# A change to a kernel

A Trainium2 kernel in raw Bass. Each change is traced through the code before it is run; then its result is given, and at the end why.

## The inputs

From the reference program:

~~~python
kernel_name = 'mk_lm_tower_d1_tok_ids1024_r4_2e9097'
~~~

The reference program's inputs, by name, type and shape:

~~~text
x: int32 [8, 512]
L0_tok_freqs: float32 [18]
L0_tok_W: float32 [256, 36]
L0_tok_b: float32 [256]
L0_tok_pad_embed: float32 [256]
L0_attn_w_qkv: float32 [768, 256]
L0_attn_w_out: float32 [256, 256]
L0_ffn_W_fc: float32 [1024, 256]
L0_ffn_ln_w: float32 [1024]
L0_ffn_ln_b: float32 [1024]
L0_ffn_W_proj: float32 [256, 1024]
~~~

## The kernel

This version passes the check below. Parts that the changes do not touch are left out, as marked.

~~~python
import concourse.bass as bass
from concourse import mybir
from contextlib import ExitStack
F32 = mybir.dt.float32
BF16 = mybir.dt.bfloat16
F16 = mybir.dt.float16
I32 = mybir.dt.int32
ALU = mybir.AluOpType
ACT = mybir.ActivationFunctionType
AX = mybir.AxisListType
P = 128
NSEQ, TILES = 8, 4
SEQ = TILES * P
D, HID = 256, 1024
HEADS, HD = 16, 16
GROUPS, GH = 4, 4
KD = D // P
HC = HID // P
NFREQ = 18
FEAT = 2 * NFREQ + 2
NT = NSEQ * TILES
TICKS = 11
SLOTS = 6
ROWS = SLOTS * HD
MROWS = 3
LOOP = (2, 5)
LN_EPS = 1e-5
EPS = 1e-6
TWO_PI = 6.283185307179586
MAGIC = 1.5 * 2.0 ** 23
NEG = -1.0e30
PI_A = round(TWO_PI * 2 ** 9) / 2 ** 9
PI_B = round((TWO_PI - PI_A) * 2 ** 27) / 2 ** 27
PI_C = TWO_PI - PI_A - PI_B
MAX_CHUNKS = [(0, 0, 4), (1, 0, 2), (1, 2, 2)] + [(2, h, 1) for h in range(GH)] + [(3, h, 1) for h in range(GH)]
SCORE_CHUNKS = [(0, h, 1) for h in range(GH)] + [(1, h, 1) for h in range(GH)] + [(2, 0, 2), (2, 2, 2), (3, 0, 4)]
LAST_CHUNK = [3, 7, 9, 10]
P_OFF = [0, 4 * SEQ, 4 * SEQ + 4 * 384, 4 * SEQ + 4 * 384 + 4 * 256]
P_LEN = 4 * (512 + 384 + 256 + 128)
ZT_TICK = {0: 0, 1: 1, 2: 2, 3: 3, 5: 4, 6: 5, 7: 6, 8: 7}
BANK_ORDER = ([(0, n) for n in ("down0", "attn", "attnT0", "attnT1", "proj0", "proj1")]
              + [(1, n) for n in ("down1", "attn", "gamma", "xT0", "xT1")]
              + [(2, n) for n in ("attn", "bias")]
              + [(3, n) for n in ("zT0", "zT1", "zT2", "zT3", "attn", "zT4", "zT5", "zT6", "zT7")])
def within(s, lo, hi):
    return lo <= s <= hi if isinstance(s, int) else lo < hi
def early(s):
    return isinstance(s, int) and s < 0
def at_most(n, most):
    return min(n, most) if isinstance(n, int) else n
def bank_present(s, g, name):
    if name in ("gamma", "bias"):
        return s == 0
    if name == "attn":
        return (1 <= s <= NSEQ) if g == 0 else (0 <= s < NSEQ)
    if name.startswith("down"):
        return 2 <= s <= NSEQ + 1
    return 1 <= s <= NSEQ
def bank_use(s, g, name):
    at = s if isinstance(s, int) else LOOP[0]
    n = sum(bank_present(x, gg, nm) for x in range(at) for gg, nm in BANK_ORDER)
    n += sum(bank_present(at, gg, nm) for gg, nm in BANK_ORDER[:BANK_ORDER.index((g, name))])
    if isinstance(s, int):
        return n
    each = sum(bank_present(LOOP[0], gg, nm) for gg, nm in BANK_ORDER)
    return s * each + (n - LOOP[0] * each)
def score_fill(s, g):
    if isinstance(s, int):
        return TICKS * min(max(4 * s + g, 0), NT) + 2 * TILES * min(max(s - 1 + (g > 2), 0), NSEQ)
    return (TICKS * 4 + 2 * TILES) * s + (TICKS * g + 2 * TILES * (-1 + (g > 2)))
def score_fill_at(s, g):
    return score_fill(s, g) + (2 * TILES if g == 2 and within(s, 1, NSEQ) else 0)
def layer_program(nc, x, freqs, tokw, tokb, tokpad, wqkv, wout, wfc, wproj, lnw, lnw_row, lnb,
                  rope_cos, rope_sin, ident_d, ident_d_b, tri_d, out):
    with ExitStack() as ctx:
        def sb(name, shape, dt):
            return ctx.enter_context(nc.sbuf_tensor(name, shape, dt))
        def pb(name):
            return ctx.enter_context(nc.psum_tensor(name, [P, 512], F32))
        def sem(name):
            return ctx.enter_context(nc.semaphore(name))
        feat_scr = nc.dram_tensor("feat_scr", [NSEQ, TILES, FEAT, P], F32, kind="Internal").ap()
        part_scr = nc.dram_tensor("part_scr", [NSEQ, 3, 4, P, SEQ], BF16, kind="Internal").ap()
        v_scr = nc.dram_tensor("v_scr", [NSEQ, P, TILES, HEADS, 2 * HD], F32, kind="Internal").ap()
        resid = sb("resid", [P, NSEQ, TILES, D], F32)
# ... lines 86 to 91 left out
        gelu = sb("gelu", [P, TILES, HID], F32)
        y_hi = sb("y_hi", [P, HC, SEQ], F16)
        y_lo = sb("y_lo", [P, HC, SEQ], F16)
        y_sb = sb("y_sb", [P, SEQ], F32)
        w_qkv = sb("w_qkv", [P, KD, 3 * D], F32)
        w_out = sb("w_out", [P, KD, D], F32)
        w_up = sb("w_up", [P, KD, HID], F16)
        w_down = sb("w_down", [P, HC, D], F16)
# ... lines 100 to 107 left out
        xn_t = sb("xn_t", [P, D], F32)
# ... lines 109 to 118 left out
        attn = sb("attn", [P, TILES, D], F32)
        attn_t = sb("attn_t", [P, KD, SEQ], F32)
# ... lines 121 to 123 left out
        out_sb = sb("out_sb", [P, 2, 2, D], F32)
# ... lines 125 to 131 left out
        lnw_c, lnb_c, lnw_s = sb("lnw_c", [P, HC], F32), sb("lnb_c", [P, HC], F32), sb("lnw_s", [P, HC], F32)
        w_max, w_rmax = sb("w_max", [P, 1], F32), sb("w_rmax", [P, 1], F32)
# ... lines 134 to 148 left out
        qk_bank = pb("qk_bank")
        out_bank = pb("out_bank")
        x_in, weights_in, w3_in = sem("x_in"), sem("weights_in"), sem("w3_in")
# ... lines 152 to 159 left out
        xnT_ps, xnT_sb, qk_ps, v_ps, v_kept = sem("xnT_ps"), sem("xnT_sb"), sem("qk_ps"), sem("v_ps"), sem("v_kept")
# ... lines 161 to 166 left out
        max_split, maxT_ps, maxT_sb = sem("max_split"), sem("maxT_ps"), sem("maxT_sb")
# ... lines 168 to 170 left out
        bank_full, bank_read = sem("bank_full"), sem("bank_read")
        ln2_hop, ln2_var, ln2_rstd, ln2_done = sem("ln2_hop"), sem("ln2_var"), sem("ln2_rstd"), sem("ln2_done")
        biased, x_hi_done = sem("biased"), sem("x_hi_done")
        ln3_hop, ln3_var, ln3_rstd, z_done = sem("ln3_hop"), sem("ln3_var"), sem("ln3_rstd"), sem("z_done")
        y_kept, y_hi_done, y_lo_done = sem("y_kept"), sem("y_hi_done"), sem("y_lo_done")
        stored = [sem("stored0"), sem("stored1")]
        def wait(eng, s, n):
            if not isinstance(n, int) or n > 0:
                eng.wait_ge(s, n)
        def apart(eng, passed):
            eng.sem_inc(passed, 1)
        def walk(eng, step):
            for s in range(-2, LOOP[0]):
                for g in range(4):
                    step(s, g)
            with eng.Fori(LOOP[0], LOOP[1]) as s:
                for g in range(4):
                    step(s, g)
            for s in range(LOOP[1], NSEQ + 2):
                for g in range(4):
                    step(s, g)
        def embed_bank(s, g):
            return pv_bank if early(s if g else s - 1) else qk_bank
        def ahead(s, g, lead):
            return (s, g + lead) if g + lead < 4 else (s + 1, g + lead - 4)
        block = ctx.enter_context(nc.Block())
        @block.sync
        def _(sp):
# ... lines 199 to 212 left out
            def step(s, g):
                T = 4 * s + g
# ... lines 215 to 244 left out
                    if within(q, 1, NSEQ):
                        sp.wait_ge(pv_done, 4 * T)
                    sp.dma_start(v_cur[:, r, :, :, :], v_scr[q, :, :, r * GH:(r + 1) * GH, :]).then_inc(v_in[r], 16)
                if g < 2 and within(s, 2, NSEQ + 1):
                    sp.wait_ge(bank_read, bank_use(s, g, f"down{g}") + 1)
                    sp.dma_start(out[s - 2, 2 * g:2 * g + 2].rearrange("t p d -> p t d"), out_sb[:, g, :, :]).then_inc(stored[g], 16)
            for i in range(2):
                sp.dma_start(feat_cur[0:FEAT, i, :], feat_scr[0, i]).then_inc(feat_in[i], 16)
            walk(sp, step)
# ... lines 254 to 256 left out
        def _(pool):
# ... lines 258 to 260 left out
            def pow_half(dst, src, var, rstd, n):
                pool.wait_ge(var, n)
                pool.tensor_tensor(dst, src, m_half[:, 0:dst.shape[1]], ALU.pow).then_inc(rstd, 1)
            def diagonal(s, g, kt, T):
                pool.wait_ge(score_read, score_fill_at(s, g) + LAST_CHUNK[kt] + 1)
                apart(pool, pool_passed)
                n = P * (TILES - kt)
                v = probs[:, P_OFF[kt]:P_OFF[kt] + GH * n].rearrange("p (h q) -> p h q", h=GH)[:, :, 0:P]
                pool.affine_select(out=v, in_=v, compare_op=ALU.is_ge, fill=0.0, base=0,
                                   pattern=[[0, GH], [1, P]], channel_multiplier=-1).then_inc(diag_done, 1)
            def step(s, g):
                T = 4 * s + g
# ... lines 273 to 283 left out
                    pow_half(rs1[:, :], ve1[:, :], ln1_var, ln1_rstd, n + 1)
                if score:
                    diagonal(s, g, 0, T)
                if tile:
                    pool.wait_ge(rope_terms, n)
                    wait(pool, qkT_ps, n - 1)
                    pool.tensor_tensor(roped[:, :], rope_a[:, :], rope_b[:, :], ALU.add).then_inc(rope_done, 1)
                if not early(s) and nxt:
                    pow_half(rs1[:, :], ve1[:, :], ln1_var, ln1_rstd, n + 1)
                if score:
                    diagonal(s, g, 1, T)
                if g == 1 and within(s, 1, NSEQ):
                    pool.wait_ge(ln2_done, 4 * s)
                    if isinstance(s, int) and s == 1:
                        pool.wait_ge(bank_read, bank_use(0, 2, "bias") + 1)
# ... lines 299 to 303 left out
                                       parts[1][:, :, g * P:(g + 1) * P], ALU.subtract).then_inc(part_c, 1)
                if score:
                    diagonal(s, g, 2, T)
            pow_half(rs1[:, :], ve1[:, :], ln1_var, ln1_rstd, 1)
            walk(pool, step)
        @block.scalar
        def _(act):
# ... lines 311 to 325 left out
            def exp_chunk(s, g, i, T):
                kt, h, nh = SCORE_CHUNKS[i]
                n = P * (TILES - kt)
                fill = score_fill_at(s, g) + i
                act.wait_ge(score_full, fill + 1)
                if i in (0, 4, 8, 10):
                    wait(act, pv_done, 4 * (T - 1) + kt + 1)
                a = P_OFF[kt] + h * n
                act.activation(probs[:, a:a + nh * n], score_bank[(g + i) % 2][:, 0:nh * n], ACT.Exp).then_inc(score_read, 1)
            def keep_residual(s, g, n):
                act.wait_ge(embedded, n)
                act.activation(resid[:, s + 2, g, :], embed_bank(s, g)[:, 0:D], ACT.Copy).then_inc(resid_kept, 1)
            def step(s, g):
                T = 4 * s + g
# ... lines 340 to 349 left out
                for t in range(TICKS):
# ... lines 351 to 357 left out
                        if within(mq if mr else mq - 1, 0, NSEQ):
                            act.wait_ge(rows_in[(mr - 1) % 4], 16 * ((mq if mr else mq - 1) + 1))
                        act.activation(max_rows[:, :], qk_bank[0:3 * GH * TILES, 0:P // 2].bitcast(BF16), ACT.Copy).then_inc(maxT_sb, 1)
                    if t == (2 if early(s) else 6) and nxt:
                        keep_residual(*ahead(s, g, 1), n + 1)
                    if t == 3 and within(s if g else s - 1, 0, NSEQ - 1):
                        act.wait_ge(pv_done, 4 * T)
                        act.activation(o_sb[:, :], pv_bank[:, :], ACT.Copy).then_inc(o_kept, 1)
                    if g == 0 and t in (6, 7) and outp:
                        act.wait_ge(bank_full, bank_use(s, g, f"attnT{t - 6}") + 1)
                        act.activation(attn_t[:, t - 6, :], out_bank[:, :], ACT.Copy).then_inc(bank_read, 1)
                    if g == 1 and t in (6, 8) and outp:
                        i = (t - 6) // 2
                        act.wait_ge(bank_full, bank_use(s, g, f"xT{i}") + 1)
                        act.activation(x_hi[:, 2 * i:2 * i + 2, :, :].rearrange("p a c n -> p (a c n)"), out_bank[:, :], ACT.Copy).then_inc(x_hi_done, 1)
                    if t == 5 and tile:
                        act.wait_ge(v_ps, n)
                        if g == 0:
                            wait(act, parts_out, 64 * (s + 2))
                        act.activation(v_stage[:, g, :, 0:HD], tile_bank[:, 0:D].rearrange("p (h e) -> p h e", e=HD), ACT.Copy).then_inc(v_kept, 1)
                    if g == 3 and t in ZT_TICK and outp:
                        c = ZT_TICK[t]
                        act.wait_ge(bank_full, bank_use(s, g, f"zT{c}") + 1)
                        wait(act, y_lo_done, HC * (s - 1) + c)
                        act.activation(y_sb[:, :], out_bank[:, :], ACT.Copy, scale=lnw_s[:, c:c + 1]).then_inc(bank_read, 1)
                    if t == 7 and tile:
                        act.wait_ge(qkT_ps, n)
                        act.activation(parts[0][:, :, g * P:(g + 1) * P], tile_bank[:, :].rearrange("p (c t) -> p c t", c=4), ACT.Copy).then_inc(part_a, 1)
            keep_residual(-2, 0, 1)
            walk(act, step)
        @block.vector
        def _(dve):
            def hop(sm, n, instruction):
                instruction.then_inc(sm, 1)
                dve.wait_ge(sm, n)
            def maximum_chunk(s, g, i, T):
                block_, h, nh = MAX_CHUNKS[i]
                n = P * (block_ + 1)
                use = TICKS * (T + 2) + i
                dve.wait_ge(max_full, use + 1)
                dve.tensor_reduce(out=neg_max[:, h:h + nh, block_], in_=max_bank[(g + i) % 2][:, 0:nh * n].rearrange("p (h k) -> p h k", h=nh),
                                  axis=AX.X, op=ALU.max, negate=True).then_inc(max_read, 1)
            def norm1_variance(s, g, n):
                dve.wait_ge(resid_kept, n)
                k = 2 * (n - 1)
                apart(dve, dve_passed)
                hop(ln1_hop, k + 1, dve.bn_stats(st1[:, :], resid[:, s + 2, g, :]))
                apart(dve, dve_passed)
                hop(ln1_hop, k + 2, dve.bn_aggr(mv1[:, :], st1[:, :]))
                dve.tensor_scalar(ve1[:, :], mv1[:, 1:2], LN_EPS, None, ALU.add).then_inc(ln1_var, 1)
            def norm1(s, g, n):
                dve.wait_ge(ln1_rstd, n)
                wait(dve, xnT_ps, n - 1)
                dve.tensor_scalar(xn[:, :], resid[:, s + 2, g, :], mv1[:, 0:1], rs1[:, :], ALU.subtract, ALU.mult).then_inc(ln1_done, 1)
            def step(s, g):
                T = 4 * s + g
# ... lines 414 to 444 left out
                    hop(bank_read, bank_use(0, 2, "bias") + 1, dve.tensor_copy(bias_row[:, :], out_bank[:, 0:D]))
                for t in range(TICKS):
                    if maxi and start + t < TICKS:
                        maximum_chunk(s, g, start + t, T)
                    if t == (2 if early(s) else 7) and nxt:
                        norm1_variance(*ahead(s, g, 1), n + 1)
                    if g == 0 and t == 0 and within(s, 2, NSEQ + 1) or g == 1 and t == 1 and within(s, 2, NSEQ + 1):
                        dve.wait_ge(bank_full, bank_use(s, g, f"down{g}") + 1)
                        dve.wait_ge(biased, s - 1)
                        if within(s, 3, NSEQ + 2):
                            dve.wait_ge(stored[g], 16 * (s - 2))
                        dve.scalar_tensor_tensor(out_sb[:, g, :, :], out_bank[:, :].rearrange("p (t d) -> p t d", t=2), w_max[:, :],
                                                 resid[:, s - 2, 2 * g:2 * g + 2, :], ALU.mult, ALU.add).then_inc(bank_read, 1)
                    if t == (5 if early(s) else 9) and nxt:
                        norm1(*ahead(s, g, 1), n + 1)
                    if t == 8 and tile:
                        dve.wait_ge(part_a, n)
                        wait(dve, part_c, n - 1)
                        hop(rest_done, n, dve.tensor_tensor(rest[:, :].rearrange("p (c t) -> p c t", c=4), tile_bank[:, :].rearrange("p (c t) -> p c t", c=4),
                                                            parts[0][:, :, g * P:(g + 1) * P], ALU.subtract))
                        dve.tensor_copy(parts[1][:, :, g * P:(g + 1) * P], rest[:, :].rearrange("p (c t) -> p c t", c=4)).then_inc(part_b, 1)
                    if t == 5 and within(s if g else s - 1, 0, NSEQ - 1):
                        pg = (g - 1) % 4
                        dve.wait_ge(bank_full, bank_use(s, g, "attn") + 1)
                        if g == 1:
                            wait(dve, bank_full, bank_use(s, 0, "attnT1") + 1 if not isinstance(s, int) or s >= 1 else 0)
                        o = out_bank[:, :].rearrange("p (t h e) -> p t h e", t=TILES, h=GH)
                        hop(den_hop, T, dve.reciprocal(r_den[:, :, :], o[:, :, :, HD]))
                        dve.tensor_tensor(attn[:, :, pg * 64:pg * 64 + 64].rearrange("p t (h e) -> p t h e", h=GH), o[:, :, :, 0:HD],
                                          r_den[:, :, :].unsqueeze(3).broadcast_to([P, TILES, GH, HD]), ALU.mult).then_inc(bank_read, 1)
                    if t in (0, 9) and within(s if t else s, 1, NSEQ) and (g == 0 and t == 9 or g == 1 and t == 0):
                        i = 0 if t else 1
                        dve.wait_ge(bank_full, bank_use(s, 0, f"proj{i}") + 1)
                        r2 = resid[:, s - 1, 2 * i:2 * i + 2, :]
                        dve.tensor_tensor(r2, out_bank[:, :].rearrange("p (t d) -> p t d", t=2), r2, ALU.add).then_inc(bank_read, 1)
                    if g == 1 and t == 1 and outp:
                        dve.wait_ge(bank_read, bank_use(s, 0, "proj1") + 1)
                        apart(dve, dve_passed)
                        for u in range(TILES):
                            dve.bn_stats(st2[:, u, :], resid[:, s - 1, u, :]).then_inc(ln2_hop, 1)
# ... lines 485 to 487 left out
                            dve.bn_aggr(mv2[:, u, :], st2[:, u, :]).then_inc(ln2_hop, 1)
                        dve.wait_ge(ln2_hop, 8 * s)
                        dve.tensor_scalar(ve2[:, :], mv2[:, :, 1], LN_EPS, None, ALU.add).then_inc(ln2_var, 1)
                    if g == 1 and t == 4 and outp:
                        dve.wait_ge(ln2_rstd, s)
                        for u in range(TILES):
                            dve.tensor_scalar(xn2[:, u, :], resid[:, s - 1, u, :], mv2[:, u, 0:1], rs2[:, u:u + 1], ALU.subtract, ALU.mult).then_inc(ln2_done, 1)
                    if g == 1 and t in (6, 8) and outp:
                        i = (t - 6) // 2
                        dve.wait_ge(x_hi_done, 2 * (s - 1) + i + 1)
                        dve.tensor_tensor(x_lo[:, 2 * i:2 * i + 2, :, :].rearrange("p a c n -> p (a c n)"), out_bank[:, :],
                                          x_hi[:, 2 * i:2 * i + 2, :, :].rearrange("p a c n -> p (a c n)"), ALU.subtract).then_inc(bank_read, 1)
                    if t == 4 and tile:
                        dve.wait_ge(qk_ps, n)
                        wait(dve, rope_done, n - 1)
                        if isinstance(n, int) and n == 1:
# ... lines 504 to 511 left out
                        u = t - 1
                        dve.wait_ge(ln3_rstd, s)
                        dve.tensor_scalar(gelu[:, u, :], gelu[:, u, :], mv3[:, u, 0:1], rs3[:, u:u + 1], ALU.subtract, ALU.mult).then_inc(z_done, 1)
                    if g == 3 and t in ZT_TICK and outp:
                        c = ZT_TICK[t]
                        k = bank_use(s, g, f"zT{c}") + 1
                        dve.wait_ge(bank_read, k)
                        hop(y_hi_done, HC * (s - 1) + c + 1, dve.tensor_copy(y_hi[:, c, :], y_sb[:, :]))
                        dve.tensor_tensor(y_lo[:, c, :], y_sb[:, :], y_hi[:, c, :], ALU.subtract).then_inc(y_lo_done, 1)
                if isinstance(s, int) and s == 0:
                    constants(g)
            def constants(g):
                if g == 0:
                    wf, wp = wfc_f.rearrange("p c n -> p (c n)"), wproj_f.rearrange("p c n -> p (c n)")
                    dve.tensor_reduce(out=abs_sum[:, 0:1], in_=wf, axis=AX.X, op=ALU.add, apply_absolute_value=True)
                    dve.tensor_reduce(out=abs_sum[:, 1:2], in_=wp, axis=AX.X, op=ALU.add, apply_absolute_value=True).then_inc(abs_done, 1)
                    hop(const_hop, 2, dve.tensor_reduce(out=w_max[:, :], in_=lnw_bc, axis=AX.X, op=ALU.max, apply_absolute_value=True))
                    hop(const_hop, 3, dve.tensor_scalar(w_max[:, :], w_max[:, :], 1e-30, None, ALU.max))
                    hop(const_hop, 4, dve.reciprocal(w_rmax[:, :], w_max[:, :]))
                    dve.tensor_scalar(lnw_s[:, :], lnw_c[:, :], w_rmax[:, :], None, ALU.mult)
                    dve.tensor_copy(lnb_wide, lnb_c[:, :].unsqueeze(2).broadcast_to([P, HC, P])).then_inc(down_ready, 1)
                if g == 1:
                    dve.wait_ge(bank_full, bank_use(0, 1, "gamma") + 1)
                    n_w = float(D * HID)
                    hop(const_hop, 5, dve.tensor_scalar(tau[:, :], out_bank[:, 0:2], 0.5 / n_w, 0.5 * EPS, ALU.mult, ALU.add))
                    hop(bank_read, bank_use(0, 1, "gamma") + 1, dve.tensor_scalar(ntau[:, :], out_bank[:, 0:2], -0.5 / n_w, -0.5 * EPS, ALU.mult, ALU.add))
                if g in (1, 2):
                    i = g - 1
                    w = (wfc_f, wproj_f)[i].rearrange("p c n -> p (c n)")
                    hop(const_hop, 6 + 2 * i, dve.tensor_scalar(below, w, ntau[:, i:i + 1], None, ALU.is_lt))
                    hop(const_hop, 7 + 2 * i, dve.scalar_tensor_tensor(w, w, tau[:, i:i + 1], below, ALU.is_gt, ALU.subtract))
                    dve.tensor_copy((w_up, w_down)[i][:, :, :].rearrange("p c n -> p (c n)"), w).then_inc(down_ready, 1)
            def angles():
                k = [0]
                def th(instruction):
                    k[0] += 1
                    hop(trig_hop, k[0], instruction)
# ... lines 549 to 583 left out
        def _(pe):
# ... lines 585 to 591 left out
            def bank(s, g, name):
                use = bank_use(s, g, name)
                wait(pe, bank_read, use)
                return use
            def maximum_chunk(s, g, i, T):
                block_, h, nh = MAX_CHUNKS[i]
                q, r = ahead(s, g, 2)
                n = P * (block_ + 1)
                use = TICKS * (T + 2) + i
                if i == 0:
                    pe.wait_ge(packs_in[r], 96 * (q + 1))
                    pe.wait_ge(thresholds, 2)
                wait(pe, max_read, use - 1)
                dst = max_bank[(g + i) % 2]
                for j in range(nh):
                    o = (h + j) * SEQ
                    pe.matmul(dst[:, j * n:(j + 1) * n], q_pack[0:ROWS, r, o + block_ * P:o + (block_ + 1) * P],
                              k_pack[0:ROWS, r, o:o + n], start=True, stop=False)
                    last = pe.matmul(dst[:, (j + 1) * n - P:(j + 1) * n], ident_b[:, :], tri[:, :], start=False, stop=True)
                last.then_inc(max_full, 1)
            def score_chunk(s, g, i, T):
                kt, h, nh = SCORE_CHUNKS[i]
                n = P * (TILES - kt)
                if i == 0:
                    pe.wait_ge(rows_in[g], 16 * (s + 1))
                wait(pe, score_read, score_fill_at(s, g) + i - 1)
                dst = score_bank[(g + i) % 2]
                for j in range(nh):
                    o = (h + j) * SEQ + kt * P
                    last = pe.matmul(dst[:, j * n:(j + 1) * n], k_pack[:, g, o:o + P], q_pack[:, g, o:o + n], start=True, stop=True)
                last.then_inc(score_full, 1)
            def values(s, g, kt, T):
                pe.wait_ge(diag_done, 4 * T + kt + 1)
                if kt == 0:
                    pe.wait_ge(v_in[g], 16 * (s + 1))
                    wait(pe, o_kept, T)
                n = P * (TILES - kt)
                for h in range(GH):
                    last = pe.matmul(pv_bank[32 * h:32 * h + 32, kt * P:SEQ], v_cur[:, g, kt, h, :],
                                     probs[:, P_OFF[kt] + h * n:P_OFF[kt] + (h + 1) * n], start=(kt == 0), stop=(kt == 3))
                last.then_inc(pv_done, 1)
# ... lines 633 to 642 left out
                        last = pe.matmul(score_bank[b % 2][:, :], x_part[:, u, c, :], w_up[:, c, half * 512:half * 512 + 512], start=(k == 0), stop=(k == 3))
                        k += 1
                last.then_inc(score_full, 1)
            def down_pair(s, g):
                use = bank(s, g, f"down{g}")
                pe.wait_ge(y_lo_done, HC * (s - 1))
                for j in range(2):
                    u = 2 * g + j
                    k = 0
                    for c in range(HC):
                        for y_part in (y_hi, y_lo):
                            last = pe.matmul(out_bank[:, j * D:(j + 1) * D], y_part[:, c, u * P:(u + 1) * P], w_down[:, c, :], start=(k == 0), stop=(k == 2 * HC - 1))
                            k += 1
                last.then_inc(bank_full, 1)
            def embed(s, g, n):
                pe.wait_ge(feat_in[g], 16 * (s + 3))
                if embed_bank(s, g) is qk_bank:
                    pe.wait_ge(rope_terms, n - 1)
                else:
                    wait(pe, resid_kept, n - 1)
                pe.matmul(embed_bank(s, g)[:, 0:D], feat_cur[:, g % 2, :], w_tok[:, :], start=True, stop=True).then_inc(embedded, 1)
            def step(s, g):
                T = 4 * s + g
# ... lines 666 to 680 left out
                for t in range(TICKS):
# ... lines 682 to 686 left out
                        values(ps_, pg, 2, T - 1)
                    if t == 2 and before:
                        values(ps_, pg, 3, T - 1)
                    if g == 0 and t == 0 and within(s, 2, NSEQ + 1) or g == 1 and t == 1 and within(s, 2, NSEQ + 1):
                        down_pair(s, g)
                    if t == 1 and tile:
                        pe.wait_ge(ln1_done, n)
                        wait(pe, rope_terms, n - 1)
# ... lines 695 to 703 left out
                        pe.transpose(qk_bank[0:3 * GH * TILES, 0:P // 2].bitcast(BF16), max_parts[:, :, :, :].rearrange("p a h t -> p (a h t)"), ident_b[:, :]).then_inc(maxT_ps, 1)
                    if t == (1 if early(s) else 6) and nxt:
                        embed(*ahead(s, g, 1), n + 1)
                    if t == 4 and before:
                        pe.wait_ge(o_kept, T)
                        bank(s, g, "attn")
                        for u in range(TILES):
                            last = pe.transpose(out_bank[:, u * P:(u + 1) * P], o_sb[:, u * P:(u + 1) * P], ident[:, :])
                        last.then_inc(bank_full, 1)
                    if t == 3 and tile:
                        pe.wait_ge(xnT_sb, n)
                        if isinstance(n, int) and n == 1:
                            pe.wait_ge(weights_in, 16 * 9)
                        if within(mq, 0, NSEQ - 1):
                            pe.wait_ge(maxT_sb, T + 2)
                        for c in range(KD):
                            last = pe.matmul(qk_bank[:, :], xn_t[:, c * P:(c + 1) * P], w_qkv[:, c, 0:2 * D], start=(c == 0), stop=(c == KD - 1))
                        last.then_inc(qk_ps, 1)
                    if t == 4 and tile:
                        wait(pe, rest_done, n - 1)
                        for c in range(KD):
                            last = pe.matmul(tile_bank[:, 0:D], xn_t[:, c * P:(c + 1) * P], w_qkv[:, c, 2 * D:3 * D], start=(c == 0), stop=(c == KD - 1))
                        last.then_inc(v_ps, 1)
                    if t == 6 and score:
                        values(s, g, 0, T)
                    if t == 10 and score:
                        values(s, g, 1, T)
                    if g == 0 and t in (6, 7) and outp:
                        c = t - 6
                        bank(s, g, f"attnT{c}")
                        for u in range(TILES):
                            last = pe.transpose(out_bank[:, u * P:(u + 1) * P], attn[:, u, c * P:(c + 1) * P], ident[:, :])
                        last.then_inc(bank_full, 1)
                    if g == 0 and t in (8, 10) and outp:
                        i = (t - 8) // 2
                        bank(s, g, f"proj{i}")
                        for j in range(2):
                            u = 2 * i + j
                            for c in range(KD):
                                last = pe.matmul(out_bank[:, j * D:(j + 1) * D], attn_t[:, c, u * P:(u + 1) * P], w_out[:, c, :], start=(c == 0), stop=(c == KD - 1))
                        last.then_inc(bank_full, 1)
                    if g == 1 and t in (6, 8) and outp:
                        i = (t - 6) // 2
                        if i == 0:
                            pe.wait_ge(ln2_done, 4 * s)
                        bank(s, g, f"xT{i}")
                        for j in range(2):
                            for c in range(KD):
                                last = pe.transpose(out_bank[:, (2 * j + c) * P:(2 * j + c + 1) * P], xn2[:, 2 * i + j, c * P:(c + 1) * P], ident[:, :])
                        last.then_inc(bank_full, 1)
                    if g == 3 and t in ZT_TICK and outp:
                        c = ZT_TICK[t]
                        if c == 0:
                            pe.wait_ge(z_done, 4 * s)
                        bank(s, g, f"zT{c}")
                        for u in range(TILES):
                            last = pe.transpose(out_bank[:, u * P:(u + 1) * P], gelu[:, u, c * P:(c + 1) * P], ident[:, :])
                        last.then_inc(bank_full, 1)
                    if t == 7 and tile:
                        pe.wait_ge(rope_done, n)
                        pe.wait_ge(v_kept, n)
                        for c in range(4):
# ... lines 766 to 780 left out
INPUTS = ["x", "freqs", "tokw", "tokb", "tokpad", "wqkv", "wout", "wfc", "wproj", "lnw", "lnw_row", "lnb",
          "rope_cos", "rope_sin", "ident", "ident_b", "tri"]
def kernel(x, L0_tok_freqs, L0_tok_W, L0_tok_b, L0_tok_pad_embed, L0_attn_w_qkv, L0_attn_w_out,
# ... lines 784 to 791 left out
    w_qkv = f(L0_attn_w_qkv)
# ... lines 793 to 798 left out
    def table(a, b):
        one = np.repeat(np.concatenate([a, b], axis=1), GH, axis=1)
        both = np.stack([one / np.float32(HD ** 0.5), one], axis=1)
        return lay(both.reshape(TILES, P, 2, 64).transpose(1, 0, 2, 3))
# ... lines 803 to 810 left out
    args = [nc.dram_tensor(f"in_{k}", arrays[k].shape, mybir.dt.from_np(arrays[k].dtype), kind="ExternalInput").ap() for k in INPUTS]
    out = nc.dram_tensor("out", (NSEQ, TILES, P, D), F32, kind="ExternalOutput").ap()
# ... lines 813 to 816 left out
~~~

## The check

Each version is built for the chip and then run in the instruction-level simulator with its race detector on. The run must end, and the outputs must be finite and agree with the reference within bounds. A version can fail by a data race, a semaphore race, a deadlock, NaN or inf, wrong values, a read of memory that it has not written, or a refusal by the build. The simulator fills memory that was never written with NaN and refuses most reads of bytes that still belong to an earlier tile.

## Change 1, to the kernel above

~~~diff
--- before.py
+++ after.py
@@ -37,11 +37,11 @@
 LAST_CHUNK = [3, 7, 9, 10]
 P_OFF = [0, 4 * SEQ, 4 * SEQ + 4 * 384, 4 * SEQ + 4 * 384 + 4 * 256]
 P_LEN = 4 * (512 + 384 + 256 + 128)
-ZT_TICK = {0: 0, 1: 1, 2: 2, 3: 3, 5: 4, 6: 5, 7: 6, 8: 7}
-BANK_ORDER = ([(0, n) for n in ("down0", "attn", "attnT0", "attnT1", "proj0", "proj1")]
-              + [(1, n) for n in ("down1", "attn", "gamma", "xT0", "xT1")]
-              + [(2, n) for n in ("attn", "bias")]
-              + [(3, n) for n in ("zT0", "zT1", "zT2", "zT3", "attn", "zT4", "zT5", "zT6", "zT7")])
+ZT_CHUNK = {(2, 7): 0, (2, 9): 1, (3, 0): 2, (3, 2): 3, (3, 3): 4, (3, 7): 5, (3, 8): 6, (3, 9): 7}
+BANK_ORDER = ([(0, n) for n in ("down0", "attn", "attnT0", "attnT1", "proj0")]
+              + [(1, n) for n in ("proj1", "attn", "gamma", "xT0", "xT1")]
+              + [(2, n) for n in ("down1", "attn", "bias", "zT0", "zT1")]
+              + [(3, n) for n in ("zT2", "zT3", "zT4", "attn", "zT5", "zT6", "zT7")])
 def within(s, lo, hi):
     return lo <= s <= hi if isinstance(s, int) else lo < hi
 def early(s):
@@ -92,7 +92,7 @@
         gelu = sb("gelu", [P, TILES, HID], F32)
         y_hi = sb("y_hi", [P, HC, SEQ], F16)
         y_lo = sb("y_lo", [P, HC, SEQ], F16)
-        y_sb = sb("y_sb", [P, SEQ], F32)
+        y_sb = sb("y_sb", [P, 2, SEQ], F32)
         w_qkv = sb("w_qkv", [P, KD, 3 * D], F32)
         w_out = sb("w_out", [P, KD, D], F32)
         w_up = sb("w_up", [P, KD, HID], F16)
@@ -172,7 +172,7 @@
         ln2_hop, ln2_var, ln2_rstd, ln2_done = sem("ln2_hop"), sem("ln2_var"), sem("ln2_rstd"), sem("ln2_done")
         biased, x_hi_done = sem("biased"), sem("x_hi_done")
         ln3_hop, ln3_var, ln3_rstd, z_done = sem("ln3_hop"), sem("ln3_var"), sem("ln3_rstd"), sem("z_done")
-        y_kept, y_hi_done, y_lo_done = sem("y_kept"), sem("y_hi_done"), sem("y_lo_done")
+        y_hi_done, y_lo_even, y_lo_odd = sem("y_hi_done"), sem("y_lo_even"), sem("y_lo_odd")
         stored = [sem("stored0"), sem("stored1")]
         def wait(eng, s, n):
             if not isinstance(n, int) or n > 0:
@@ -245,9 +245,10 @@
                     if within(q, 1, NSEQ):
                         sp.wait_ge(pv_done, 4 * T)
                     sp.dma_start(v_cur[:, r, :, :, :], v_scr[q, :, :, r * GH:(r + 1) * GH, :]).then_inc(v_in[r], 16)
-                if g < 2 and within(s, 2, NSEQ + 1):
-                    sp.wait_ge(bank_read, bank_use(s, g, f"down{g}") + 1)
-                    sp.dma_start(out[s - 2, 2 * g:2 * g + 2].rearrange("t p d -> p t d"), out_sb[:, g, :, :]).then_inc(stored[g], 16)
+                if g % 2 == 0 and within(s, 2, NSEQ + 1):
+                    i = g // 2
+                    sp.wait_ge(bank_read, bank_use(s, g, f"down{i}") + 1)
+                    sp.dma_start(out[s - 2, 2 * i:2 * i + 2].rearrange("t p d -> p t d"), out_sb[:, i, :, :]).then_inc(stored[i], 16)
             for i in range(2):
                 sp.dma_start(feat_cur[0:FEAT, i, :], feat_scr[0, i]).then_inc(feat_in[i], 16)
             walk(sp, step)
@@ -261,6 +262,10 @@
             def pow_half(dst, src, var, rstd, n):
                 pool.wait_ge(var, n)
                 pool.tensor_tensor(dst, src, m_half[:, 0:dst.shape[1]], ALU.pow).then_inc(rstd, 1)
+            def low_part(s, c):
+                if within(s, 1, NSEQ):
+                    pool.wait_ge(y_hi_done, HC * (s - 1) + c + 1)
+                    pool.tensor_tensor(y_lo[:, c, :], y_sb[:, 1, :], y_hi[:, c, :], ALU.subtract).then_inc(y_lo_odd, 1)
             def diagonal(s, g, kt, T):
                 pool.wait_ge(score_read, score_fill_at(s, g) + LAST_CHUNK[kt] + 1)
                 apart(pool, pool_passed)
@@ -284,6 +289,8 @@
                     pow_half(rs1[:, :], ve1[:, :], ln1_var, ln1_rstd, n + 1)
                 if score:
                     diagonal(s, g, 0, T)
+                if g == 3:
+                    low_part(s, 3)
                 if tile:
                     pool.wait_ge(rope_terms, n)
                     wait(pool, qkT_ps, n - 1)
@@ -292,6 +299,8 @@
                     pow_half(rs1[:, :], ve1[:, :], ln1_var, ln1_rstd, n + 1)
                 if score:
                     diagonal(s, g, 1, T)
+                if g == 3:
+                    low_part(s, 5)
                 if g == 1 and within(s, 1, NSEQ):
                     pool.wait_ge(ln2_done, 4 * s)
                     if isinstance(s, int) and s == 1:
@@ -304,6 +313,10 @@
                                        parts[1][:, :, g * P:(g + 1) * P], ALU.subtract).then_inc(part_c, 1)
                 if score:
                     diagonal(s, g, 2, T)
+                if g == 2:
+                    low_part(s, 1)
+                if g == 3:
+                    low_part(s, 7)
             pow_half(rs1[:, :], ve1[:, :], ln1_var, ln1_rstd, 1)
             walk(pool, step)
         @block.scalar
@@ -358,29 +371,29 @@
                         if within(mq if mr else mq - 1, 0, NSEQ):
                             act.wait_ge(rows_in[(mr - 1) % 4], 16 * ((mq if mr else mq - 1) + 1))
                         act.activation(max_rows[:, :], qk_bank[0:3 * GH * TILES, 0:P // 2].bitcast(BF16), ACT.Copy).then_inc(maxT_sb, 1)
-                    if t == (2 if early(s) else 6) and nxt:
+                    if t == (2 if early(s) else 7) and nxt:
                         keep_residual(*ahead(s, g, 1), n + 1)
                     if t == 3 and within(s if g else s - 1, 0, NSEQ - 1):
                         act.wait_ge(pv_done, 4 * T)
                         act.activation(o_sb[:, :], pv_bank[:, :], ACT.Copy).then_inc(o_kept, 1)
-                    if g == 0 and t in (6, 7) and outp:
-                        act.wait_ge(bank_full, bank_use(s, g, f"attnT{t - 6}") + 1)
-                        act.activation(attn_t[:, t - 6, :], out_bank[:, :], ACT.Copy).then_inc(bank_read, 1)
-                    if g == 1 and t in (6, 8) and outp:
-                        i = (t - 6) // 2
+                    if g == 0 and t in (8, 9) and outp:
+                        act.wait_ge(bank_full, bank_use(s, g, f"attnT{t - 8}") + 1)
+                        act.activation(attn_t[:, t - 8, :], out_bank[:, :], ACT.Copy).then_inc(bank_read, 1)
+                    if g == 1 and t in (8, 10) and outp:
+                        i = (t - 8) // 2
                         act.wait_ge(bank_full, bank_use(s, g, f"xT{i}") + 1)
                         act.activation(x_hi[:, 2 * i:2 * i + 2, :, :].rearrange("p a c n -> p (a c n)"), out_bank[:, :], ACT.Copy).then_inc(x_hi_done, 1)
-                    if t == 5 and tile:
+                    if t == 6 and tile:
                         act.wait_ge(v_ps, n)
                         if g == 0:
                             wait(act, parts_out, 64 * (s + 2))
                         act.activation(v_stage[:, g, :, 0:HD], tile_bank[:, 0:D].rearrange("p (h e) -> p h e", e=HD), ACT.Copy).then_inc(v_kept, 1)
-                    if g == 3 and t in ZT_TICK and outp:
-                        c = ZT_TICK[t]
+                    if (g, t) in ZT_CHUNK and outp:
+                        c = ZT_CHUNK[g, t]
                         act.wait_ge(bank_full, bank_use(s, g, f"zT{c}") + 1)
-                        wait(act, y_lo_done, HC * (s - 1) + c)
-                        act.activation(y_sb[:, :], out_bank[:, :], ACT.Copy, scale=lnw_s[:, c:c + 1]).then_inc(bank_read, 1)
-                    if t == 7 and tile:
+                        wait(act, y_lo_odd if c % 2 else y_lo_even, HC // 2 * (s - 1) + c // 2)
+                        act.activation(y_sb[:, c % 2, :], out_bank[:, :], ACT.Copy, scale=lnw_s[:, c:c + 1]).then_inc(bank_read, 1)
+                    if t == 9 and tile:
                         act.wait_ge(qkT_ps, n)
                         act.activation(parts[0][:, :, g * P:(g + 1) * P], tile_bank[:, :].rearrange("p (c t) -> p c t", c=4), ACT.Copy).then_inc(part_a, 1)
             keep_residual(-2, 0, 1)
@@ -446,39 +459,38 @@
                 for t in range(TICKS):
                     if maxi and start + t < TICKS:
                         maximum_chunk(s, g, start + t, T)
-                    if t == (2 if early(s) else 7) and nxt:
+                    if t == (2 if early(s) else 8) and nxt:
                         norm1_variance(*ahead(s, g, 1), n + 1)
-                    if g == 0 and t == 0 and within(s, 2, NSEQ + 1) or g == 1 and t == 1 and within(s, 2, NSEQ + 1):
-                        dve.wait_ge(bank_full, bank_use(s, g, f"down{g}") + 1)
+                    if g % 2 == 0 and t == 4 and within(s, 2, NSEQ + 1):
+                        i = g // 2
+                        dve.wait_ge(bank_full, bank_use(s, g, f"down{i}") + 1)
                         dve.wait_ge(biased, s - 1)
                         if within(s, 3, NSEQ + 2):
-                            dve.wait_ge(stored[g], 16 * (s - 2))
-                        dve.scalar_tensor_tensor(out_sb[:, g, :, :], out_bank[:, :].rearrange("p (t d) -> p t d", t=2), w_max[:, :],
-                                                 resid[:, s - 2, 2 * g:2 * g + 2, :], ALU.mult, ALU.add).then_inc(bank_read, 1)
-                    if t == (5 if early(s) else 9) and nxt:
+                            dve.wait_ge(stored[i], 16 * (s - 2))
+                        dve.scalar_tensor_tensor(out_sb[:, i, :, :], out_bank[:, :].rearrange("p (t d) -> p t d", t=2), w_max[:, :],
+                                                 resid[:, s - 2, 2 * i:2 * i + 2, :], ALU.mult, ALU.add).then_inc(bank_read, 1)
+                    if t == (6 if early(s) else 10) and nxt:
                         norm1(*ahead(s, g, 1), n + 1)
-                    if t == 8 and tile:
+                    if t == 10 and tile:
                         dve.wait_ge(part_a, n)
                         wait(dve, part_c, n - 1)
                         hop(rest_done, n, dve.tensor_tensor(rest[:, :].rearrange("p (c t) -> p c t", c=4), tile_bank[:, :].rearrange("p (c t) -> p c t", c=4),
                                                             parts[0][:, :, g * P:(g + 1) * P], ALU.subtract))
                         dve.tensor_copy(parts[1][:, :, g * P:(g + 1) * P], rest[:, :].rearrange("p (c t) -> p c t", c=4)).then_inc(part_b, 1)
-                    if t == 5 and within(s if g else s - 1, 0, NSEQ - 1):
+                    if t == 6 and within(s if g else s - 1, 0, NSEQ - 1):
                         pg = (g - 1) % 4
                         dve.wait_ge(bank_full, bank_use(s, g, "attn") + 1)
-                        if g == 1:
-                            wait(dve, bank_full, bank_use(s, 0, "attnT1") + 1 if not isinstance(s, int) or s >= 1 else 0)
                         o = out_bank[:, :].rearrange("p (t h e) -> p t h e", t=TILES, h=GH)
                         hop(den_hop, T, dve.reciprocal(r_den[:, :, :], o[:, :, :, HD]))
                         dve.tensor_tensor(attn[:, :, pg * 64:pg * 64 + 64].rearrange("p t (h e) -> p t h e", h=GH), o[:, :, :, 0:HD],
                                           r_den[:, :, :].unsqueeze(3).broadcast_to([P, TILES, GH, HD]), ALU.mult).then_inc(bank_read, 1)
-                    if t in (0, 9) and within(s if t else s, 1, NSEQ) and (g == 0 and t == 9 or g == 1 and t == 0):
-                        i = 0 if t else 1
-                        dve.wait_ge(bank_full, bank_use(s, 0, f"proj{i}") + 1)
+                    if g == 1 and t in (0, 2) and outp:
+                        i = t // 2
+                        dve.wait_ge(bank_full, bank_use(s, i, f"proj{i}") + 1)
                         r2 = resid[:, s - 1, 2 * i:2 * i + 2, :]
                         dve.tensor_tensor(r2, out_bank[:, :].rearrange("p (t d) -> p t d", t=2), r2, ALU.add).then_inc(bank_read, 1)
-                    if g == 1 and t == 1 and outp:
-                        dve.wait_ge(bank_read, bank_use(s, 0, "proj1") + 1)
+                    if g == 1 and t == 2 and outp:
+                        dve.wait_ge(bank_read, bank_use(s, 1, "proj1") + 1)
                         apart(dve, dve_passed)
                         for u in range(TILES):
                             dve.bn_stats(st2[:, u, :], resid[:, s - 1, u, :]).then_inc(ln2_hop, 1)
@@ -488,16 +500,16 @@
                             dve.bn_aggr(mv2[:, u, :], st2[:, u, :]).then_inc(ln2_hop, 1)
                         dve.wait_ge(ln2_hop, 8 * s)
                         dve.tensor_scalar(ve2[:, :], mv2[:, :, 1], LN_EPS, None, ALU.add).then_inc(ln2_var, 1)
-                    if g == 1 and t == 4 and outp:
+                    if g == 1 and t == 5 and outp:
                         dve.wait_ge(ln2_rstd, s)
                         for u in range(TILES):
                             dve.tensor_scalar(xn2[:, u, :], resid[:, s - 1, u, :], mv2[:, u, 0:1], rs2[:, u:u + 1], ALU.subtract, ALU.mult).then_inc(ln2_done, 1)
-                    if g == 1 and t in (6, 8) and outp:
-                        i = (t - 6) // 2
+                    if g == 1 and t in (8, 10) and outp:
+                        i = (t - 8) // 2
                         dve.wait_ge(x_hi_done, 2 * (s - 1) + i + 1)
                         dve.tensor_tensor(x_lo[:, 2 * i:2 * i + 2, :, :].rearrange("p a c n -> p (a c n)"), out_bank[:, :],
                                           x_hi[:, 2 * i:2 * i + 2, :, :].rearrange("p a c n -> p (a c n)"), ALU.subtract).then_inc(bank_read, 1)
-                    if t == 4 and tile:
+                    if t == 5 and tile:
                         dve.wait_ge(qk_ps, n)
                         wait(dve, rope_done, n - 1)
                         if isinstance(n, int) and n == 1:
@@ -512,12 +524,13 @@
                         u = t - 1
                         dve.wait_ge(ln3_rstd, s)
                         dve.tensor_scalar(gelu[:, u, :], gelu[:, u, :], mv3[:, u, 0:1], rs3[:, u:u + 1], ALU.subtract, ALU.mult).then_inc(z_done, 1)
-                    if g == 3 and t in ZT_TICK and outp:
-                        c = ZT_TICK[t]
-                        k = bank_use(s, g, f"zT{c}") + 1
-                        dve.wait_ge(bank_read, k)
-                        hop(y_hi_done, HC * (s - 1) + c + 1, dve.tensor_copy(y_hi[:, c, :], y_sb[:, :]))
-                        dve.tensor_tensor(y_lo[:, c, :], y_sb[:, :], y_hi[:, c, :], ALU.subtract).then_inc(y_lo_done, 1)
+                    if (g, t - 1) in ZT_CHUNK and outp:
+                        c = ZT_CHUNK[g, t - 1]
+                        dve.wait_ge(bank_read, bank_use(s, g, f"zT{c}") + 1)
+                        dve.tensor_copy(y_hi[:, c, :], y_sb[:, c % 2, :]).then_inc(y_hi_done, 1)
+                        if c % 2 == 0:
+                            dve.wait_ge(y_hi_done, HC * (s - 1) + c + 1)
+                            dve.tensor_tensor(y_lo[:, c, :], y_sb[:, 0, :], y_hi[:, c, :], ALU.subtract).then_inc(y_lo_even, 1)
                 if isinstance(s, int) and s == 0:
                     constants(g)
             def constants(g):
@@ -643,17 +656,18 @@
                         last = pe.matmul(score_bank[b % 2][:, :], x_part[:, u, c, :], w_up[:, c, half * 512:half * 512 + 512], start=(k == 0), stop=(k == 3))
                         k += 1
                 last.then_inc(score_full, 1)
-            def down_pair(s, g):
-                use = bank(s, g, f"down{g}")
-                pe.wait_ge(y_lo_done, HC * (s - 1))
-                for j in range(2):
-                    u = 2 * g + j
-                    k = 0
-                    for c in range(HC):
-                        for y_part in (y_hi, y_lo):
-                            last = pe.matmul(out_bank[:, j * D:(j + 1) * D], y_part[:, c, u * P:(u + 1) * P], w_down[:, c, :], start=(k == 0), stop=(k == 2 * HC - 1))
-                            k += 1
-                last.then_inc(bank_full, 1)
+            def down_piece(s, g, t):
+                i, u = g // 2, g + t // 2
+                if t == 0:
+                    bank(s, g, f"down{i}")
+                for c in range(t % 2 * HC // 2, (t % 2 + 1) * HC // 2):
+                    if g == 0 and t < 2:
+                        pe.wait_ge(y_lo_odd if c % 2 else y_lo_even, HC // 2 * (s - 2) + c // 2 + 1)
+                    for k, y_part in enumerate((y_hi, y_lo)):
+                        last = pe.matmul(out_bank[:, t // 2 * D:(t // 2 + 1) * D], y_part[:, c, u * P:(u + 1) * P], w_down[:, c, :],
+                                         start=(c + k == 0), stop=(c + k == HC))
+                if t == 3:
+                    last.then_inc(bank_full, 1)
             def embed(s, g, n):
                 pe.wait_ge(feat_in[g], 16 * (s + 3))
                 if embed_bank(s, g) is qk_bank:
@@ -687,8 +701,8 @@
                         values(ps_, pg, 2, T - 1)
                     if t == 2 and before:
                         values(ps_, pg, 3, T - 1)
-                    if g == 0 and t == 0 and within(s, 2, NSEQ + 1) or g == 1 and t == 1 and within(s, 2, NSEQ + 1):
-                        down_pair(s, g)
+                    if g % 2 == 0 and t < 4 and within(s, 2, NSEQ + 1):
+                        down_piece(s, g, t)
                     if t == 1 and tile:
                         pe.wait_ge(ln1_done, n)
                         wait(pe, rope_terms, n - 1)
@@ -704,22 +718,24 @@
                         pe.transpose(qk_bank[0:3 * GH * TILES, 0:P // 2].bitcast(BF16), max_parts[:, :, :, :].rearrange("p a h t -> p (a h t)"), ident_b[:, :]).then_inc(maxT_ps, 1)
                     if t == (1 if early(s) else 6) and nxt:
                         embed(*ahead(s, g, 1), n + 1)
-                    if t == 4 and before:
+                    if t == 5 and before:
                         pe.wait_ge(o_kept, T)
                         bank(s, g, "attn")
                         for u in range(TILES):
                             last = pe.transpose(out_bank[:, u * P:(u + 1) * P], o_sb[:, u * P:(u + 1) * P], ident[:, :])
                         last.then_inc(bank_full, 1)
-                    if t == 3 and tile:
-                        pe.wait_ge(xnT_sb, n)
-                        if isinstance(n, int) and n == 1:
-                            pe.wait_ge(weights_in, 16 * 9)
-                        if within(mq, 0, NSEQ - 1):
-                            pe.wait_ge(maxT_sb, T + 2)
-                        for c in range(KD):
-                            last = pe.matmul(qk_bank[:, :], xn_t[:, c * P:(c + 1) * P], w_qkv[:, c, 0:2 * D], start=(c == 0), stop=(c == KD - 1))
-                        last.then_inc(qk_ps, 1)
-                    if t == 4 and tile:
+                    if t in (3, 4) and tile:
+                        c = t - 3
+                        if c == 0:
+                            pe.wait_ge(xnT_sb, n)
+                            if isinstance(n, int) and n == 1:
+                                pe.wait_ge(weights_in, 16 * 9)
+                            if within(mq, 0, NSEQ - 1):
+                                pe.wait_ge(maxT_sb, T + 2)
+                        last = pe.matmul(qk_bank[:, :], xn_t[:, c * P:(c + 1) * P], w_qkv[:, c, 0:2 * D], start=(c == 0), stop=(c == KD - 1))
+                        if c == 1:
+                            last.then_inc(qk_ps, 1)
+                    if t == 5 and tile:
                         wait(pe, rest_done, n - 1)
                         for c in range(KD):
                             last = pe.matmul(tile_bank[:, 0:D], xn_t[:, c * P:(c + 1) * P], w_qkv[:, c, 2 * D:3 * D], start=(c == 0), stop=(c == KD - 1))
@@ -728,22 +744,22 @@
                         values(s, g, 0, T)
                     if t == 10 and score:
                         values(s, g, 1, T)
-                    if g == 0 and t in (6, 7) and outp:
-                        c = t - 6
+                    if g == 0 and t in (7, 8) and outp:
+                        c = t - 7
                         bank(s, g, f"attnT{c}")
                         for u in range(TILES):
                             last = pe.transpose(out_bank[:, u * P:(u + 1) * P], attn[:, u, c * P:(c + 1) * P], ident[:, :])
                         last.then_inc(bank_full, 1)
-                    if g == 0 and t in (8, 10) and outp:
-                        i = (t - 8) // 2
+                    if (g, t) in ((0, 10), (1, 1)) and outp:
+                        i = g
                         bank(s, g, f"proj{i}")
                         for j in range(2):
                             u = 2 * i + j
                             for c in range(KD):
                                 last = pe.matmul(out_bank[:, j * D:(j + 1) * D], attn_t[:, c, u * P:(u + 1) * P], w_out[:, c, :], start=(c == 0), stop=(c == KD - 1))
                         last.then_inc(bank_full, 1)
-                    if g == 1 and t in (6, 8) and outp:
-                        i = (t - 6) // 2
+                    if g == 1 and t in (7, 9) and outp:
+                        i = (t - 7) // 2
                         if i == 0:
                             pe.wait_ge(ln2_done, 4 * s)
                         bank(s, g, f"xT{i}")
@@ -751,15 +767,15 @@
                             for c in range(KD):
                                 last = pe.transpose(out_bank[:, (2 * j + c) * P:(2 * j + c + 1) * P], xn2[:, 2 * i + j, c * P:(c + 1) * P], ident[:, :])
                         last.then_inc(bank_full, 1)
-                    if g == 3 and t in ZT_TICK and outp:
-                        c = ZT_TICK[t]
+                    if (g, t) in ZT_CHUNK and outp:
+                        c = ZT_CHUNK[g, t]
                         if c == 0:
                             pe.wait_ge(z_done, 4 * s)
                         bank(s, g, f"zT{c}")
                         for u in range(TILES):
                             last = pe.transpose(out_bank[:, u * P:(u + 1) * P], gelu[:, u, c * P:(c + 1) * P], ident[:, :])
                         last.then_inc(bank_full, 1)
-                    if t == 7 and tile:
+                    if t == 8 and tile:
                         pe.wait_ge(rope_done, n)
                         pe.wait_ge(v_kept, n)
                         for c in range(4):
~~~

### Trace

1. Hunks in order.
   - `ZT_TICK` becomes `ZT_CHUNK` keyed by (g, t). `BANK_ORDER` moves proj1 to g 1, down1 to g 2 and zT0/zT1 to g 2.
   - `y_sb` becomes `[P, 2, SEQ]`. `y_lo_done` splits into `y_lo_even` and `y_lo_odd`; `y_kept` goes.
   - SP stores out at g 0 and 2.
   - Pool gains `low_part` for chunks 1, 3, 5, 7.
   - ACT moves the residual copy, attnT, xT, v, zT and `parts[0]` ticks.
   - DVE moves variance, down, norm1, rest, attn, proj, ln2, xn2, x_lo, rope and y. The attnT1 wait goes.
   - PE splits down into four pieces and qk into two, and moves attn, v, attnT, proj0, proj1, xT, zT and qkT.

2. Does the issue order on `out_bank` equal `BANK_ORDER`?
   - g 0: down0 t 0–3, attn t 5, attnT t 7 and 8, proj0 t 10.
   - g 1: proj1 t 1, attn t 5, xT t 7 and 9.
   - g 2: down1 t 0–3, attn t 5, zT0 t 7, zT1 t 9.
   - g 3: zT2 t 0, zT3 t 2, zT4 t 3, attn t 5, zT5–7 t 7–9.
   
   This matches the list. Gamma and bias exist at s 0 only; their PE lines are left out, but no down, xT or zT use exists at s 0. Counts: s = 2, 3, 4 have the same uses (down from 2), so the linear formula in `bank_use` holds. At s = 9 only down0 and down1 remain, and `walk` reaches s = 9, g = 2.

3. Is each bank use released before the next? PE calls `bank(...)` before every new use, and down calls it at t 0 only. No other `out_bank` writer falls between t 0 and t 3 at g 0 or g 2. The readers increment `bank_read` once each: DVE for down, attn, proj, gamma, bias and `x_lo`, ACT for attnT and zT. `x_hi` increments `x_hi_done`, and DVE waits on that before it reads. So two engines never share the bank at one time.

4. Down flags. `start=(c + k == 0)` holds at c 0, k 0 only; `stop=(c + k == HC)` at c 7, k 1 only. Pieces t 0/1 fill columns 0–255 and t 2/3 fill columns 256–511. The second start clears the bits of the whole bank, as the Trainium skill's PSUM page says, but not the data, and the first group has ended. Row tile `u = g + t // 2` gives 0, 0, 1, 1 and 2, 2, 3, 3, which is right.

5. Does down wait for its operands? At g 0, t 0 and t 1 the waits are `HC // 2 * (s - 2) + c // 2 + 1`. For s = 2: c 0 needs even ≥ 1, c 1 odd ≥ 1, c 6 even ≥ 4, c 7 odd ≥ 4. Sequence s-1 produces four on each. An odd `y_lo` follows `y_hi_done` ≥ 8(s-1)+c+1, so `y_hi` is covered too. Later pieces follow on the same PE queue. Closed.

6. Overwrites of y. Down1 reads all of `y_hi` and `y_lo` at (2, 0–3). The first new `y_hi[0]` waits for `bank_read` of zT0, which follows PE's zT0 transposes, and the TensorE page has matmuls complete in program order. Pool's `y_lo[1]` is behind `y_hi_done` in the same chain.

7. `y_sb` halves. ACT's chunk c waits on its parity's count 4(s-1)+c//2.
   - c 2 needs even 4(s-1)+1, which is chunk 0.
   - c 3 needs odd +1, which is chunk 1.
   - c 0 and c 1 need every earlier sequence.
   
   DVE's `y_hi` read of half 1 precedes Pool's subtract through `y_hi_done`, so `y_lo_odd` covers both readers. For half 0 DVE waits on `y_hi_done` before the subtract that raises `y_lo_even`. Each of the three semaphores has one incrementing engine.

8. Pool legality: `low_part` reads fp32 and fp16 in SBUF and writes fp16, with no PSUM. Shapes are all [128, 512]. `part_c` on Pool already mixes fp32 with the `parts` dtype. The growth is 2 KiB per partition; the total cannot be formed since buffers are left out.

9. Can Pool's new waits close a cycle? At g 3 Pool runs, in the printed lines, diagonal 0, low 3, rope, pow, diagonal 1, low 5, `part_c`, diagonal 2, low 7.
   - low 3 needs DVE (3,3), from ACT (3,2), which needs low 1. low 1 ends Pool's g 2 and needs DVE (2,10).
   - Rope then feeds PE qkT at t 8; its `rope_terms` come at DVE t 5.
   - low 5 needs DVE t 8, whose variance comes first and serves the pow ahead of low 5.
   - ACT (3,9) zT7 needs low 5; then `parts[0]`, then DVE rest and `part_b` at t 10, then `part_c`, and DVE's `y_hi[7]` after. low 7 follows.
   
   Every edge points backwards. Diagonal 1, needed by values at t 10, stands ahead of low 5.

10. Other tick edges.
    - DVE down t 4 after PE t 3; attn t 6 after PE t 5; rope t 5 after qk t 4.
    - PE embed t 6 needs rope t 5; ACT residual t 7; variance t 8; norm1 t 10.
    - ACT v t 6 after PE t 5; qkT t 8 needs v and rope; `parts[0]` t 9; rest t 10.
    - attnT1 on PE t 8 needs ACT t 8's first copy, which needs PE t 7.
    - proj0 at (0,10) needs ACT (0,9); xT1 t 9 needs DVE t 8.
    
    None waits on a later tick of a waiting engine.

11. The removed `attnT1` wait guarded DVE's write of `attn` columns 0–63 at g 1 against PE's attnT reads. DVE now waits at (1, 0) for `bank_full` of proj0, a later PE use than attnT1, whenever attnT exists (s 1–8). At s 0 there is none. Closed.

12. proj and ln2: `bank_use(s, i, f"proj{i}")` names (0, proj0) and (1, proj1), both in the list. The `bn_stats` wait on proj1's count covers both adds. `attn_t` is next written by ACT only after later PE transposes.

13. qk split: c 0 at t 3 and c 1 at t 4 leave `qk_bank` open. The max transpose must come before, since PE at t 3 waits `maxT_sb`; embed is t 6 for non-early s and `pv_bank` for early s. V at t 5 still reads `xn_t` before the next xnT on the same queue.

14. Does zT0 at (2,7) come too soon for gelu? PE waits `z_done` ≥ 4s. The normalisation has `u = t - 1`, so t 1–4; its g is left out. In the passing code g 3 would have blocked DVE at its own t 0, so it lies at g 2 or earlier, before t 7.

15. SP: at g 2 it waits for down1's read, DVE t 4, then goes on to g 3 loads. `stored[1]` is needed only one sequence later. The leading loads are left out; the visible ones come before the store in their step.

16. Weighing: no fault found in the printed lines. The riskiest access is Pool's read of `y_sb[:, 1, :]` against ACT's next write, closed by `wait(act, y_lo_odd if c % 2 else y_lo_even, ...)`. Left-out lines keep some doubt. The forecast is a pass.

Verdict before the run: it passes the check (chance of passing: 82 in 100).

### Result

The version passed the check.

## Why change 1 passed

A near version deadlocked:

~~~text
DeadlockException: Deadlock detected!
simulate(): machine quiescent with 8 timeline(s) still parked — deadlock:
  Core 0: DVE waits for ACT, ACT waits for PL, PL waits for DVE.
  The program has branches, so an instruction said to be still to come may never run.
  Core 0: DVE is stuck at I-3603 (EventSemaphore, just before kernel.py:476): part_a (Sem138) is 15 and must be >= 16. ACT I-1721 (Activation, kernel.py:397) would add 1, but comes 1 instruction after I-1719, where ACT is stuck; 8 more instructions would add to it.
[cut]
~~~

From that version to this one:

~~~diff
--- before.py
+++ after.py
@@ -300,4 +300,6 @@
                 if score:
                     diagonal(s, g, 1, T)
+                if g == 3:
+                    low_part(s, 5)
                 if g == 1 and within(s, 1, NSEQ):
                     pool.wait_ge(ln2_done, 4 * s)
@@ -315,5 +317,4 @@
                     low_part(s, 1)
                 if g == 3:
-                    low_part(s, 5)
                     low_part(s, 7)
             pow_half(rs1[:, :], ve1[:, :], ln1_var, ln1_rstd, 1)
~~~

The easiest place to break is Pool's position for chunk 5 at g 3. At t 9 ACT first runs `zT7`, waiting on `y_lo_odd` for `HC // 2 * (s - 1) + c // 2`. At s 1 that is 3, so `low_part` must have run for 1, 3 and 5. Only then does ACT issue the `parts[0]` copy that raises `part_a`. DVE waits on `part_a` at t 10 before it raises `part_b`, and Pool's `part_c` subtract likely waits for that.

In this version `low_part(s, 5)` stands right after `diagonal(s, g, 1, T)`, ahead of `part_c`. It needs only DVE's `y_hi` copy at t 8, so ACT is released.

The near version put `low_part(s, 5)` after `diagonal(s, g, 2, T)`, hence behind `part_c`. Its message gives the cycle: DVE for ACT, ACT for Pool, Pool for DVE. DVE is stuck on `part_a`, 15 of 16, which fits s 1, g 3, the first sequence with zT chunks. ACT is stuck at I-1719, likely the `y_lo_odd` wait, before I-1721. The rule comes from the code and the message: a queue held at a wait issues nothing behind it.

The trace in hindsight. Step 9 decided it: it listed Pool's g 3 order and ran low 5, zT7, `parts[0]`, `part_b`, `part_c` as a chain without a cycle, which is the chain the near version closes. No step's conclusion is false here. Step 6 overstates one clause: down1 reads row tiles 2 and 3 only, and down0 has read tiles 0 and 1 earlier on the same PE queue. Steps 8, 13 and 14 rested partly on left-out lines (the dtype of `parts`, the place of the max transpose, the g of the gelu normalisation), and step 2 on the unseen gamma and bias matmuls. The pass settles these doubts for the simulator only. A run on a chip is not run.

To carry over. When work moves to another engine's in-order queue, check that each moved instruction stands ahead of any wait there that depends, through other engines, on that instruction's own increment; here `low_part(s, 5)` had to precede `part_c`.
